# Thinning the semaphore waits of the expert feed-forward pipeline on the tensor, scalar and vector engines

A Trainium2 kernel in raw Bass, reviewed for correctness before it was run.

## The reference

~~~python
import numpy as np
import jax
import jax.numpy as jnp
def _softmax(x, axis=-1):
    return jax.nn.softmax(x, axis=axis)
def _gelu(x):
    return jax.nn.gelu(x, approximate=True)
def _silu(x):
    return jax.nn.silu(x)
def _sigmoid(x):
    return jax.nn.sigmoid(x)
def _layernorm(x, axis=-1, eps=1e-05):
    m = jnp.mean(x, axis=axis, keepdims=True)
    v = jnp.var(x, axis=axis, keepdims=True)
    return (x - m) / jnp.sqrt(v + eps)
def _scatter_add(tgt, idx, src, axis=0):
    return tgt.at[idx].add(src)
def _segment_sum(src, seg, n):
    return jax.ops.segment_sum(src, seg, n)
kernel_name = 'mk_adaln_d1_jaxref_r8_867e32'
def setup_inputs(seed: int=0):
    np.random.seed(seed)
    _w = jnp.asarray
    def _L0_attn_setup():
        import jax, jax.numpy as jnp
        import numpy as np
        import math
        D_MODEL = 128
        NUM_HEADS = 16
        D_K = D_MODEL // NUM_HEADS
        B, S = (2, 256)
        def _linear_weight(key, out_f, in_f):
            return jax.random.normal(key, (out_f, in_f), jnp.float32) * math.sqrt(2.0 / in_f)
        key = jax.random.key(seed)
        ks = jax.random.split(key, 5)
        x = jax.random.normal(ks[0], (B, S, D_MODEL), jnp.float32)
        return {'x': x, 'Wq': _linear_weight(ks[1], D_MODEL, D_MODEL), 'bq': jnp.zeros((D_MODEL,), jnp.float32), 'Wk': _linear_weight(ks[2], D_MODEL, D_MODEL), 'bk': jnp.zeros((D_MODEL,), jnp.float32), 'Wv': _linear_weight(ks[3], D_MODEL, D_MODEL), 'bv': jnp.zeros((D_MODEL,), jnp.float32), 'Wo': _linear_weight(ks[4], D_MODEL, D_MODEL), 'bo': jnp.zeros((D_MODEL,), jnp.float32)}
    _L0_attn_in = _L0_attn_setup()
    def _L0_ffn_setup():
        import jax, jax.numpy as jnp
        import numpy as np
        B, T, E = (2, 256, 128)
        NEXP, TOPK, INTER = (8, 2, 176)
        key = jax.random.key(seed)
        ks = jax.random.split(key, 5)
        s = 0.02
        return {'x': jax.random.normal(ks[0], (B, T, E), dtype=jnp.float32), 'gate_w': jax.random.normal(ks[1], (NEXP, E), dtype=jnp.float32) * s, 'wg': jax.random.normal(ks[2], (NEXP, INTER, E), dtype=jnp.float32) * s, 'wu': jax.random.normal(ks[3], (NEXP, INTER, E), dtype=jnp.float32) * s, 'wd': jax.random.normal(ks[4], (NEXP, E, INTER), dtype=jnp.float32) * s}
    _L0_ffn_in = _L0_ffn_setup()
    _L0_c = _w((lambda *s: np.random.randn(*s).astype(np.float32) * 0.05)(16, 128))
    _L0_wmod = _w((lambda *s: np.random.randn(*s).astype(np.float32) * 0.05)(128, 6 * 128) * 128 ** (-0.5))
    _d = {'L0_attn_x': _L0_attn_in['x'], 'L0_attn_Wq': _L0_attn_in['Wq'], 'L0_attn_bq': _L0_attn_in['bq'], 'L0_attn_Wk': _L0_attn_in['Wk'], 'L0_attn_bk': _L0_attn_in['bk'], 'L0_attn_Wv': _L0_attn_in['Wv'], 'L0_attn_bv': _L0_attn_in['bv'], 'L0_attn_Wo': _L0_attn_in['Wo'], 'L0_attn_bo': _L0_attn_in['bo'], 'L0_ffn_gate_w': _L0_ffn_in['gate_w'], 'L0_ffn_wg': _L0_ffn_in['wg'], 'L0_ffn_wu': _L0_ffn_in['wu'], 'L0_ffn_wd': _L0_ffn_in['wd'], 'L0_c': _L0_c, 'L0_wmod': _L0_wmod}
    _x0 = _d['L0_attn_x']
    _d['L0_attn_x'] = jax.random.normal(jax.random.fold_in(jax.random.key(seed), 1), (16, 512, 128), dtype=_x0.dtype)
    del _x0
    return _d
def reference(L0_attn_x, L0_attn_Wq, L0_attn_bq, L0_attn_Wk, L0_attn_bk, L0_attn_Wv, L0_attn_bv, L0_attn_Wo, L0_attn_bo, L0_ffn_gate_w, L0_ffn_wg, L0_ffn_wu, L0_ffn_wd, L0_c, L0_wmod):
    def _L0_attn_ref(x, Wq, bq, Wk, bk, Wv, bv, Wo, bo):
        import jax, jax.numpy as jnp
        import numpy as np
        import math
        D_MODEL = 128
        NUM_HEADS = 16
        D_K = D_MODEL // NUM_HEADS
        B, S = (2, 256)
        def _linear_weight(key, out_f, in_f):
            return jax.random.normal(key, (out_f, in_f), jnp.float32) * math.sqrt(2.0 / in_f)
        b, s, _ = x.shape
        q = jnp.einsum('bsd,ed->bse', x, Wq) + bq
        k = jnp.einsum('bsd,ed->bse', x, Wk) + bk
        v = jnp.einsum('bsd,ed->bse', x, Wv) + bv
        q = q.reshape(b, s, NUM_HEADS, D_K).transpose(0, 2, 1, 3)
        k = k.reshape(b, s, NUM_HEADS, D_K).transpose(0, 2, 1, 3)
        v = v.reshape(b, s, NUM_HEADS, D_K).transpose(0, 2, 1, 3)
        scores = jnp.einsum('bhqd,bhkd->bhqk', q, k) / math.sqrt(D_K)
        attn = jax.nn.softmax(scores, axis=-1)
        out = jnp.einsum('bhqk,bhkd->bhqd', attn, v)
        out = out.transpose(0, 2, 1, 3).reshape(b, s, D_MODEL)
        return jnp.einsum('bsd,ed->bse', out, Wo) + bo
    def _L0_ffn_ref(x, gate_w, wg, wu, wd):
        import jax, jax.numpy as jnp
        import numpy as np
        B, T, E = (2, 256, 128)
        NEXP, TOPK, INTER = (8, 2, 176)
        scores = jnp.einsum('btd,ed->bte', x, gate_w)
        topk_scores, topk_idx = jax.lax.top_k(scores, TOPK)
        topk_probs = jax.nn.softmax(topk_scores, axis=-1)
        onehot = jax.nn.one_hot(topk_idx, NEXP, dtype=x.dtype)
        gating = jnp.sum(onehot * topk_probs[..., None], axis=-2)
        g = jnp.einsum('btd,eid->btei', x, wg)
        u = jnp.einsum('btd,eid->btei', x, wu)
        h = jax.nn.silu(g) * u
        expert_out = jnp.einsum('btei,edi->bted', h, wd)
        y = jnp.sum(gating[..., None] * expert_out, axis=-2)
        return y
    x = L0_attn_x
    mod = (_silu(L0_c) @ L0_wmod).reshape(L0_c.shape[0], 6, 1, -1)
    sa, ca, ga, sb, cb, gb = (mod[:, 0], mod[:, 1], mod[:, 2], mod[:, 3], mod[:, 4], mod[:, 5])
    ga = (2 * (ga >= 0) - 1) * jnp.maximum(jnp.abs(ga), 0.25)
    gb = (2 * (gb >= 0) - 1) * jnp.maximum(jnp.abs(gb), 0.25)
    h = _layernorm(x, axis=-1) * (1 + ca) + sa
    x = x + ga * _L0_attn_ref(h, L0_attn_Wq, L0_attn_bq, L0_attn_Wk, L0_attn_bk, L0_attn_Wv, L0_attn_bv, L0_attn_Wo, L0_attn_bo)
    h = _layernorm(x, axis=-1) * (1 + cb) + sb
    x = x + gb * _L0_ffn_ref(h, L0_ffn_gate_w, L0_ffn_wg, L0_ffn_wu, L0_ffn_wd)
    return x
_drawn_inputs = setup_inputs
def setup_inputs(seed=0):
    import zlib
    import numpy as np
    out = dict(_drawn_inputs(seed))
    spreads = {'L0_attn_bq': (0.0, 0.687),
     'L0_attn_bk': (0.0, 0.8),
     'L0_attn_bv': (0.0, 0.1),
     'L0_attn_bo': (0.0, 0.327)}
    factors = {'L0_ffn_gate_w': 8.0, 'L0_ffn_wg': 8.0, 'L0_ffn_wu': 8.0, 'L0_ffn_wd': 8.0}
    for name, (base, spread) in spreads.items():
        noise = np.random.default_rng([zlib.crc32(name.encode()), seed]).standard_normal(out[name].shape)
        drawn = base * np.exp(spread * noise) if base else spread * noise
        out[name] = jnp.asarray(drawn.astype(out[name].dtype))
    for name, factor in factors.items():
        out[name] = (out[name] * factor).astype(out[name].dtype)
    return out
~~~

## The kernel before

This version passed the check below.

Parts that the change does not touch are left out, as marked.

~~~python
import math
from contextlib import ExitStack
import concourse.bass as bass
import numpy as np
from concourse import mybir
F32 = mybir.dt.float32
BF16 = mybir.dt.bfloat16
I32 = mybir.dt.int32
U32 = mybir.dt.uint32
ALU = mybir.AluOpType
ACT = mybir.ActivationFunctionType
AX = mybir.AxisListType
P = 128
NB, S, D = 16, 512, 128
NH, DK = 16, 8
NE, INTER = 8, 176
QT = S // P
NT = NB * QT
HID = NE * INTER
NC = HID // P
HALF = INTER // 2
EPS = 1e-5
SCALE = 1.0 / math.sqrt(DK)
PAIRS = NH // 2
GROUP = 4
NG = NH // GROUP
NS = NB * NG
TERMS = 6
SIDE = 64
STACK = TERMS * DK
SHIFT = SIDE - 2
assert SIDE % DK == 0 and TERMS <= SIDE // DK - 2
VW = 32
STACK_DMAS = TERMS
PRM = 12
RSTD, NMR, CA, SA, GA, GABO = 0, 4, 8, 9, 10, 11
PV_BANK, MISC_BANK = 6, 7
XT_BANK, GU_BANK, HT_BANK, Y_BANK = 0, 1, 3, 4
SCORE_BANK, EXP_BANK = 0, 3
STEPS = NH * QT // 2
AHEAD_STEPS = 16
SBB = 8
NSB = NB // SBB
FULL = SBB * QT
REGION = FULL + 1
REGIONS = NE + 1
TILES = 2 * SBB * QT + NE
X_ROWS = NSB * REGIONS * REGION * P
XW = D + 2
BLANKS = 2 * NSB * NE
Y_ROWS = 2 * NB * S + BLANKS * P
NTILE = NSB * TILES
PAIR = 2 * TILES // SBB
NPAIR = NTILE // PAIR
SLOTS = 18
AHEAD = 8
LAG = SBB // 2
PADDED = -(-PAIR // 4) * 4
PACK, ID_BITS = 6, 3
PACKS = PAIR // PACK
assert PAIR % PACK == 0 and NE == 1 << ID_BITS
ROW_C, ROW_S, ROW_KEEP, ROW_AT, ROW_BASE, ROW_G = (sum((D, D, 1, 1, NE)[:i]) for i in range(6))
ROW_N = ROW_G + D
MAP_TILE, MAP_TRI, MAP_THR, MAP_FILL, MAP_PACK, MAP_N = (sum((TILES, NE * NE, FULL, NSB * NE, TILES)[:i]) for i in range(6))
MAP_STEPS = 16
ROOT_SEED = float(0x5F3759DF)
LATE = ([(NB, k) for k in range(GROUP, NH)] + [(NB + 1, 2)] + [None] * 4 + [(NB + 1, 3), None]
        + [(NB + 1, k) for k in range(6, NH)] + [None, None, (NB + 2, 2)])
LATE_PAIRS = 3
NORM_AT, PLACE_AT = LATE.index((NB, 12)) + 1, (LATE.index((NB + 1, 2)) + 1, LATE.index((NB + 2, 2)) + 1)
POOL_O, POOL_ROWS, POOL_PLACE = 0, 0, (LATE.index((NB + 1, 2)) + 1, LATE.index((NB + 2, 2)) + 3)
COUNT_AT = (NB - 1, 0)
MAP_BURST = 3
NORM_STEPS, ROUTE_STEPS, PLACE_STEPS = 5, 17, 10
# ... lines 75 to 83 left out
def batch_of(n, d):
    return n if d is None else d * 2 + n
def along(eng, sem, f, q, d):
    v = f(q) if d is None else d * (f(q + 1) - f(q)) + f(q)
    if not isinstance(v, int) or v > 0:
# ... lines 89 to 109 left out
def adaln_block(nc, x, Wq, bq, Wk, bk, Wv, bv, Wo, bo, gate_w, wg, wu, wd, c, wmod,
                ident_c, tri_c, rank_c, slots_c, map_c, place_c, out):
    with ExitStack() as ctx:
        def sb(name, shape, dt=F32):
            return ctx.enter_context(nc.sbuf_tensor(name, shape, dt))
        def sem(name):
            return ctx.enter_context(nc.semaphore(name))
        prm_d = nc.dram_tensor("prm_d", [NB, P, PRM], F32, kind="Internal").ap()
        row_d = nc.dram_tensor("row_d", [NB, ROW_N], F32, kind="Internal").ap()
        xs_d = nc.dram_tensor("xs_d", [X_ROWS, XW], F32, kind="Internal").ap()
        ys_d = nc.dram_tensor("ys_d", [Y_ROWS, D], F32, kind="Internal").ap()
        x1_d = nc.dram_tensor("x1_d", [NB, S, D], F32, kind="Internal").ap()
# ... lines 122 to 244 left out
        ps = ctx.enter_context(nc.psum_tensor("ps", [P, 8, S], F32))
# ... lines 246 to 301 left out
        xt_ready = sem("xt_ready")
        xt_taken = sem("xt_taken")
        gu_ready = sem("gu_ready")
        silu_done = sem("silu_done")
        hid_ready = sem("hid_ready")
        hidt_ready = sem("hidt_ready")
        hidt_taken = sem("hidt_taken")
        y_ready = sem("y_ready")
        y_taken = sem("y_taken")
        sums_loaded = [sem(f"sums_loaded{i}") for i in range(2)]
# ... lines 312 to 318 left out
        N_CONSTS, N_MORE = 12, 5
        EARLY = NB // 4
        PART_OF = ((0, 1, 2, 0, 1, 0), (0, 1, 2, 1, 2, 2))
        SETUP_W, SETUP_GC, SETUP_MOD, SETUP_MOD2, SETUP_FFN = range(5)
        FFN_GROUPS = ([(w, c0, min(4, NC - c0), P) for w in range(2) for c0 in range(0, NC, 4)]
                      + [(2, c0, 4, HALF) for c0 in range(0, 2 * NE, 4)])
        N_SETUP = SETUP_FFN + len(FFN_GROUPS)
        FIRST, LOOP = 4, (NB - 6) // 2
# ... lines 327 to 330 left out
        LAST_BY_PE = (1, 2, 3, 5, 6, 7)
# ... lines 332 to 347 left out
        def _(sp):
# ... lines 349 to 484 left out
            def load_tile(m, q, d, row):
                along(sp, y_stored[m % SLOTS], lambda q: 16 * ((PAIR * q + m) // SLOTS), q, d)
                sp.dma_start(x_in[m % SLOTS], xs_d[bass.ds(row, P), :]).then_inc(x_loaded[m % SLOTS], 16)
            def results(n, d, v):
                return rows_by_four(ys_d[bass.ds(n * S + v * NB * S if d is None else d * (2 * S) + (n * S + v * NB * S), S), :])
            def load_sums(j, q, d):
                along(sp, out_stored[j], lambda q: 16 * (q - LAG), q, d)
                n = 2 * (q - LAG) + j
                b = n if d is None else d * 2 + n
# ... lines 494 to 497 left out
            def store_out(j, q, d):
                along(sp, sum_step[j], lambda q: 6 * (q - LAG + 1), q, d)
                n = 2 * (q - LAG) + j
                b = n if d is None else d * 2 + n
# ... lines 502 to 523 left out
            OPEN_AT = divmod(TILES - AHEAD, PAIR)
            FILL_AT = [(LATE_PAIRS - 1, 8), (LATE_PAIRS - 1, 13)]
            LOAD_AT = [SLOTS - AHEAD, SLOTS - AHEAD + 1]
# ... lines 527 to 565 left out
        def _(pe):
# ... lines 567 to 665 left out
                        if looks:
                            if k == 8 and half == 0:
                                for i in range(2):
                                    wait(pe, stacked[i], lambda b: 16 * STACK_DMAS * (b + 2), b, d)
                            wait(pe, maxes_done, lambda b: 2 * (STEPS * b + step + AHEAD_STEPS) - 1, b, d)
                            for side in range(2):
                                rows = slice(SIDE * side, SIDE * side + SHIFT)
                                mm = pe.matmul(ps[:, bank_of(SCORE_BANK, side, step), :], q_st[bs % 2][rows, js, P * t:P * (t + 1)],
                                               k_st[bs % 2][rows, js, :], start=True, stop=True)
                            mm.then_inc(scores_ready, 1)
                        if exps:
                            if hh == 0 and half == 0:
                                wait(pe, shift_stacked, lambda b: 32 * (NG * b + g + 1), b, d)
                            wait(pe, exps_done, lambda b: 2 * (STEPS * b + step) - 1, b, d)
                            for side in range(2):
                                rows = slice(SIDE * side, SIDE * side + SHIFT + 2)
                                mm = pe.matmul(ps[:, bank_of(EXP_BANK, side, step), :], k_st[b % 2][rows, j, P * t:P * (t + 1)],
                                               q_st[b % 2][rows, j, :], start=True, stop=True)
                            mm.then_inc(st_ready, 1)
                        if half:
                            weigh_values(b, g, hh, d)
                        misc_steps(b, k, half, d)
            def weigh_values(b, g, hh, d):
                s = NG * b + g
                if 0 <= s - 1 < NS:
                    gp, bp = (g - 1) % NG, b + (g - 1) // NG
                    if hh == 0:
                        wait(pe, exps_done, lambda b: 4 * GROUP * (NG * b + g), b, d)
                        wait(pe, pv_taken, lambda b: NG * b + g - 1, b, d)
                        if gp == 0:
                            wait(pe, misc_drained, lambda b: at["v", b] + 1, b, d)
                    for i in range(GROUP):
                        mm = pe.matmul(ps[VW * i:VW * (i + 1), PV_BANK, :], v_aug[bp % 2][:, hh, GROUP * gp + i, :],
                                       probs[:, gp % 2, i, S * hh:S * (hh + 1)], start=(hh == 0), stop=(hh == QT - 1))
                    if hh == QT - 1:
                        mm.then_inc(pv_ready, 1)
            def batch(b, d=None):
                for k in range(NH):
                    slot(b, k, d)
            def count_tokens(i):
                pe.wait_ge(map_step, MAP_STEPS * i + 1)
                pe.matmul(misc[0:1, 0:NE], ones[:, :], counts, start=True, stop=True).then_inc(counts_summed, 1)
            misc_step("hT", 0, 0, None)
            misc_step("q", 0, 0, None)
            misc_step("k", 0, 0, None)
            ffn_weights()
            pe.wait_ge(setup_drained, N_SETUP)
            pe.wait_ge(fills_done, 7)
            pe.wait_ge(more_loaded, 16 * N_MORE)
            for b in range(-1, FIRST):
                batch(b)
            with pe.Fori(0, LOOP) as d:
                batch(FIRST, d)
                batch(FIRST + 1, d)
            for b in range(FIRST + 2 * LOOP, NB - 1):
                batch(b)
            batch(NB - 1)
            for k in range(GROUP):
                slot(NB, k)
            pe.wait_ge(map_step, MAP_STEPS)
            pe.wait_ge(exps_done, 2 * STEPS * NB)
            def turn_rows(m, q, d):
                along(pe, x_loaded[m % SLOTS], lambda q: 16 * ((PAIR * q + m) // SLOTS + 1), q, d)
                along(pe, xt_taken, lambda q: PAIR * q + m, q, d)
                pe.transpose(ps[:, XT_BANK, 0:P], x_in[m % SLOTS][:, 0:D], ident[:, :]).then_inc(xt_ready, 1)
            def up(m, q, d, e):
                along(pe, xt_taken, lambda q: PAIR * q + m + 1, q, d)
                along(pe, hid_ready, lambda q: PAIR * q + m - 1, q, d)
                pe.matmul(ps[:, GU_BANK + m % 2, 0:2 * INTER].rearrange("p (a h) -> p a h", a=2), x_t[m % 2],
                          wgu_t[:, :, :, :].rearrange("p a c h -> p a (c h)")[:, :, bass.ds(e * INTER, INTER)],
                          start=True, stop=True).then_inc(gu_ready, 1)
            def turn_hidden(m, q, d):
                along(pe, hid_ready, lambda q: PAIR * q + m + 1, q, d)
                along(pe, hidt_taken, lambda q: PAIR * q + m, q, d)
                for i in range(2):
                    mm = pe.transpose(ps[0:HALF, HT_BANK, P * i:P * (i + 1)], hid[m % 2][:, HALF * i:HALF * (i + 1)],
                                      ident[:, :])
                mm.then_inc(hidt_ready, 1)
            def down(m, q, d, e):
                along(pe, hidt_taken, lambda q: PAIR * q + m + 1, q, d)
                along(pe, y_taken, lambda q: PAIR * q + m - 1, q, d)
                for i in range(2):
                    mm = pe.matmul(ps[:, Y_BANK + m % 2, 0:D], hid_t[m % 2][:, P * i:P * (i + 1)],
                                   wd_t[:, bass.ds(e * 2 + i, 1), :].rearrange("p a d -> p (a d)"),
                                   start=(i == 0), stop=(i == 1))
                mm.then_inc(y_ready, 1)
            def pair(q, d=None):
                at_pack = slice(PACKS * (q + 1) - 1, PACKS * (q + 1) + 3) if d is None else bass.ds(d * PACKS + (PACKS * (q + 1) - 1), 4)
                packs = nc.values_load_multi_w_load_instructions(
                    tile_experts[:, at_pack], engines=[mybir.EngineType.PE], min_val=0, max_val=NE ** PACK - 1,
                    skip_runtime_bounds_check_because="a sum of PACK ids below NE, each times another power of NE")[1]
                experts = {}
                def unpack(m):
                    experts[m] = nc.snap((packs[1 + m // PACK] >> (ID_BITS * (m % PACK))) & (NE - 1), engines=[mybir.EngineType.PE])
                if PAIR * q < NTILE:
                    unpack(0)
                for m in range(PAIR):
                    i = PAIR * q + m
                    if i < NTILE:
                        up(m, q, d, experts[m])
                    if i + 1 < NTILE:
                        turn_rows(m + 1, q, d)
                    if m == 0 and i:
                        unpack(-2)
                        unpack(-1)
                    if i < NTILE and m + 1 < PAIR:
                        unpack(m + 1)
                    if 0 <= i - 1 < NTILE:
                        turn_hidden(m - 1, q, d)
                    if 0 <= i - 2 < NTILE:
                        down(m - 2, q, d, experts[m - 2])
                    if i < len(LATE):
                        if LATE[i]:
                            slot(*LATE[i])
                    elif i == len(LATE):
                        count_tokens(NSB - 1)
            turn_rows(0, 0, None)
            for q in range(LATE_PAIRS):
                pair(q)
            for q in range(LATE_PAIRS, LAG):
                pair(q)
            pe.wait_ge(map_step, MAP_STEPS * NSB)
            for q in range(LAG, NPAIR + 1):
                pair(q)
            for i in LAST_BY_PE:
                pe.wait_ge(last_loaded[i], 48)
                pe.matmul(ps[:, i, :], ident[:, :], y_last[i][:, 0:S], start=True, stop=False)
                pe.matmul(ps[:, i, :], ident[:, :], y_last[i][:, S:2 * S], start=False, stop=True).then_inc(last_step[i], 1)
        @block.scalar
        def _(act):
            act.wait_ge(consts_loaded, 16 * N_CONSTS)
            act.activation(c_silu[:, :], c_nat[:, :], ACT.Silu).then_inc(c_ready, 1)
            act.copy(b_perm[:, :].rearrange("p (h e j) -> p j h e", h=2, e=DK),
                     b_nat[0:2, :].rearrange("p (j h e) -> p j h e", h=2, e=DK)).then_inc(c_ready, 1)
            act.wait_ge(setup_filled, SETUP_W + 1)
            bank = ps[:, SETUP_W % 2, :]
            for i in range(2):
                act.copy(w_t[:, i, :].rearrange("p (h e j) -> p j h e", h=2, e=DK),
                         bank[:, P * i:P * (i + 1)].rearrange("p (j h e) -> p j h e", h=2, e=DK))
            act.copy(w_t[:, 2:4, :].rearrange("p a d -> p (a d)"), bank[:, 2 * P:4 * P]).then_inc(setup_drained, 1)
            act.wait_ge(setup_filled, SETUP_GC + 1)
            bank = ps[:, SETUP_GC % 2, :]
            act.copy(gw_t[:, :], bank[:, 0:NE])
# ... lines 809 to 841 left out
                elif kind == "h2T":
                    ins = act.copy(h2_t[:, :], misc)
                elif kind == "y":
                    wait(act, xr_loaded, lambda n: 32 * (n + 1), n, d)
                    ins = act.activation(z[:, :], misc, ACT.Identity, scale=prm_t[:, GA:GA + 1], bias=prm_t[:, GABO:GABO + 1])
                ins.then_inc(misc_drained, 1)
            def group_drain(kind, n, g, d):
                wait(act, misc_filled, lambda n: at[kind, NG * n + g] + 1, n, d)
                if kind == "shift":
                    wait(act, shift_ready, lambda n: NG * n + g - 1, n, d)
                    ins = act.activation(shift_n[g % 2][:, :], misc[0:4 * QT, 0:P], ACT.Identity, scale=-1.0)
                else:
                    wait(act, o_ready, lambda n: NG * n + g - 1, n, d)
                    ins = act.copy(o_s[g % 2][:, :, :, :],
                                   misc.rearrange("p (t i e) -> p t i e", t=QT, i=GROUP)[:, :, :, 0:DK + 1])
                ins.then_inc(misc_drained, 1)
            def slot(b, k, d=None):
                    g, hh = divmod(k, GROUP)
                    s = NG * b + g
                    for half in range(2):
                        t, step = 2 * (hh % 2) + half, 2 * k + half
                        if hh == 0 and half == 0 and 0 <= s - 2 < NS:
                            wait(act, pv_ready, lambda b: NG * b + g - 1, b, d)
                            if s - 4 >= 0:
                                wait(act, misc_filled, lambda b: at["o", NG * b + g - 4] + 1, b, d)
                            act.copy(o_aug[g % 2][:, :], ps[:, PV_BANK, :]).then_inc(pv_taken, 1)
                        if 0 <= s < NS:
                            pair_at = 2 * (hh // 2)
                            wait(act, st_ready, lambda b: STEPS * b + step + 1, b, d)
                            for side in range(2):
                                act.activation(probs[:, g % 2, pair_at + side, S * t:S * (t + 1)],
                                               ps[:, bank_of(EXP_BANK, side, step), :], ACT.Exp, scale=SCALE).then_inc(exps_done, 1)
                        other = misc_at(b, k, half)
                        if other and other[0] in ("hT", "q", "k", "v", "oT", "y", "h2T"):
                            misc_drain(*other, d)
                        elif other and other[0] in ("shift", "o"):
                            group_drain(other[0], other[1] // NG, other[1] % NG, d)
                    if k == 14 and 0 <= b - 2 < NB:
                        wait(act, route_step, lambda b: ROUTE_STEPS * (b - 2) + 14, b, d)
                        wait(act, place_step, lambda b: PLACE_STEPS * (b - 2), b, d)
                        act.activation(odds[:, 0, :], top[:, 3, :], ACT.Exp).then_inc(odds_ready, 1)
            def batch(b, d=None):
                for k in range(NH):
                    slot(b, k, d)
            normalise_first()
            misc_drain("hT", 0, None)
            misc_drain("q", 0, None)
            misc_drain("k", 0, None)
            ffn_weights()
            for b in range(-1, FIRST):
                batch(b)
            with act.Fori(0, LOOP) as d:
                batch(FIRST, d)
                batch(FIRST + 1, d)
            for b in range(FIRST + 2 * LOOP, NB):
                batch(b)
            for k in range(GROUP):
                slot(NB, k)
            def pair(q, d=None):
                for m in range(PAIR):
                    i = PAIR * q + m
                    if i + 1 < NTILE:
                        along(act, xt_ready, lambda q: PAIR * q + m + 2, q, d)
                        along(act, gu_ready, lambda q: PAIR * q + m, q, d)
                        act.copy(x_t[(m + 1) % 2], ps[:, XT_BANK, 0:P]).then_inc(xt_taken, 1)
                    if i < NTILE:
                        along(act, gu_ready, lambda q: PAIR * q + m + 1, q, d)
                        along(act, hid_ready, lambda q: PAIR * q + m - 1, q, d)
                        act.activation(silu[m % 2], ps[:, GU_BANK + m % 2, 0:INTER], ACT.Silu).then_inc(silu_done, 1)
                    if 0 <= i - 2 < NTILE:
                        along(act, y_ready, lambda q: PAIR * q + m - 1, q, d)
                        along(act, y_stored[(m - 2) % SLOTS], lambda q: 16 * ((PAIR * q + m - 2) // SLOTS), q, d)
                        act.activation(y_out[(m - 2) % SLOTS], ps[:, Y_BANK + m % 2, 0:D], ACT.Identity,
                                       scale=x_in[(m - 2) % SLOTS][:, D:D + 1]).then_inc(y_taken, 1)
                    if i < len(LATE) and LATE[i]:
                        slot(*LATE[i])
            act.wait_ge(xt_ready, 1)
            act.copy(x_t[0], ps[:, XT_BANK, 0:P]).then_inc(xt_taken, 1)
            for q in range(LATE_PAIRS):
                pair(q)
            for q in range(LATE_PAIRS, NPAIR + 1):
                pair(q)
        @block.vector
        def _(dve):
            steps = [0]
            def settled(ins):
                steps[0] += 1
                ins.then_inc(dve_step, 1)
                dve.wait_ge(dve_step, steps[0])
            def inverse_root(step, v, y, t):
                step(dve.tensor_scalar(y.bitcast(I32), v.bitcast(I32), -0.5, ROOT_SEED, ALU.mult, ALU.add))
                for _ in range(3):
                    step(dve.scalar_tensor_tensor(t, y, -0.5, y, ALU.mult, ALU.mult))
                    step(dve.tensor_tensor(t, t, v, ALU.mult))
                    step(dve.scalar_tensor_tensor(y, t, 1.5, y, ALU.add, ALU.mult))
            settled(dve.memset(before[:, :], 0.0))
            def moments(quarters):
                for q in quarters:
                    dve.wait_ge(x_all_loaded[q], 16)
                    for t in range(NT // 4 * q, NT // 4 * (q + 1)):
                        ins = dve.bn_stats(st6[:, t, :], x_all[:, t, :])
                    settled(ins)
                    for t in range(NT // 4 * q, NT // 4 * (q + 1)):
                        ins = dve.bn_aggr(mv[:, t, :], st6[:, t, :])
                settled(ins)
                tiles = slice(NT // 4 * quarters[0], NT // 4 * (quarters[-1] + 1))
                batches = slice(NB // 4 * quarters[0], NB // 4 * (quarters[-1] + 1))
                settled(dve.tensor_scalar(rs4[:, 0, tiles], mv[:, tiles, 1], EPS, None, ALU.add))
                inverse_root(settled, rs4[:, 0, tiles], rs4[:, 1, tiles], rs4[:, 2, tiles])
                rstd = rs4[:, 1, tiles].rearrange("p (b t) -> p b t", t=QT)
                settled(dve.tensor_copy(prm[:, batches, RSTD:RSTD + QT], rstd))
                return dve.scalar_tensor_tensor(prm[:, batches, NMR:NMR + QT],
                                                mv[:, tiles, 0].rearrange("p (b t) -> p b t", t=QT), -1.0, rstd, ALU.mult, ALU.mult)
            def away_from_zero(gate, scratch, to):
                sign, size, neg = scratch
                settled(dve.tensor_scalar(sign, gate, 0.0, 2.0, ALU.is_ge, ALU.mult))
                settled(dve.tensor_scalar(sign, sign, -1.0, None, ALU.add))
                settled(dve.tensor_scalar(neg, gate, -1.0, None, ALU.mult))
                settled(dve.tensor_tensor(size, neg, gate, ALU.max))
                settled(dve.tensor_scalar(size, size, 0.25, None, ALU.max))
                return dve.tensor_tensor(to, sign, size, ALU.mult)
            settled(moments([0]))
            dve.wait_ge(setup_drained, SETUP_MOD + 1)
            settled(dve.tensor_copy(prm[:, :, SA], mod[:, 0, :]))
            dve.tensor_scalar(prm[:, :, CA], mod[:, 1, :], 1.0, None, ALU.add).then_inc(prm_ready, 1)
            settled(away_from_zero(mod[:, 2, :], (gtmp[:, i, :] for i in range(3)), prm[:, :, GA]))
            dve.tensor_scalar(prm[:, :, GABO], prm[:, :, GA], bias[:, 3:4], None, ALU.mult).then_inc(prm_ready, 1)
            settled(moments([1, 2, 3]))
            dve.wait_ge(setup_drained, SETUP_MOD2 + 1)
            settled(dve.tensor_copy(row_s[:, ROW_S:ROW_S + D], mod_r[:, 0, :]))
            settled(dve.tensor_scalar(row_s[:, ROW_C:ROW_C + D], mod_r[:, 1, :], 1.0, None, ALU.add))
# ... lines 973 to 1036 left out
            BATCH_TILES = NH * QT
            STATS_AT = 11
            AGGR_AT = QT * (STATS_AT + 1)
            ROUTER_AT = ([BATCH_TILES + 27 + 2 * i for i in range(16)] + [BATCH_TILES + 61, BATCH_TILES + 62]
# ... lines 1041 to 1151 left out
            def sum_part(j, i, q, d):
# ... lines 1153 to 1155 left out
                if i == 0:
                    along(dve, sums_loaded[j], lambda q: 64 * (q - LAG + 1), q, d)
                if op:
                    along(dve, sum_step[j], lambda q: 6 * (q - LAG) + i - 1, q, d)
                if op == 0:
                    ins = dve.tensor_tensor(y, y, y_sum[j][:, S + half * S // 2:S + (half + 1) * S // 2], ALU.add)
# ... lines 1162 to 1164 left out
                    ins = dve.tensor_tensor(y, y, x1_l[j][:, own], ALU.add)
                ins.then_inc(sum_step[j], 1)
            def last_norm(part):
                n = NB - 1
                mean, var, rstd, tmp = mv_b[:, :, 0], ln2[:, 0, :], ln2[:, 1, :], ln2[:, 2, :]
                scale, shift_by = (row[n % 2][:, c0:c0 + D].unsqueeze(1).to_broadcast([P, QT, D]) for c0 in (ROW_C, ROW_S))
                to, again = (h2[n % 2][:, v, :, 0:D] for v in range(2))
                if part == 0:
                    dve.wait_ge(row_loaded[n % 2], 16 * (n // 2 + 1))
                    dve.wait_ge(scattered, 16 * 2 * QT * (n - 1))
                    dve.wait_ge(stats_ready, n + 1)
                    dve.wait_ge(ln2_step, NORM_STEPS * n)
                    dve.tensor_tensor(to, x1_s[:, :, :], mean.unsqueeze(2).to_broadcast([P, QT, D]), ALU.subtract).then_inc(ln2_step, 1)
                elif part == 1:
                    settled(dve.tensor_scalar(var, mv_b[:, :, 1], EPS, None, ALU.add))
                    settled(dve.tensor_scalar(rstd.bitcast(I32), var.bitcast(I32), -0.5, ROOT_SEED, ALU.mult, ALU.add))
                elif part in (2, 3, 4):
                    settled(dve.scalar_tensor_tensor(tmp, rstd, -0.5, rstd, ALU.mult, ALU.mult))
                    settled(dve.tensor_tensor(tmp, tmp, var, ALU.mult))
                    settled(dve.scalar_tensor_tensor(rstd, tmp, 1.5, rstd, ALU.add, ALU.mult))
                elif part == 5:
                    dve.wait_ge(ln2_step, NORM_STEPS * n + 1)
                    dve.tensor_tensor(to, to, rstd.unsqueeze(2).to_broadcast([P, QT, D]), ALU.mult).then_inc(ln2_step, 1)
                elif part == 6:
                    dve.wait_ge(ln2_step, NORM_STEPS * n + 2)
                    dve.tensor_tensor(to, to, scale, ALU.mult).then_inc(ln2_step, 1)
                elif part == 7:
                    dve.wait_ge(ln2_step, NORM_STEPS * n + 3)
                    dve.tensor_tensor(again, to, shift_by, ALU.add).then_inc(ln2_step, 1)
                elif part == 8:
                    dve.wait_ge(ln2_step, NORM_STEPS * n + 4)
                    dve.tensor_tensor(to, to, shift_by, ALU.add).then_inc(h2_ready, 1)
            def late_place(n, part):
                weight = h2[n % 2][:, :, :, D]
                if part == 0:
                    dve.wait_ge(misc_drained, at["where", n] + 1)
                    dve.wait_ge(place_step, PLACE_STEPS * n)
                    dve.tensor_tensor(spread[:, :, :].rearrange("p (v t) e -> p v t e", t=QT), chosen[:, :, :, :],
                                      route[:, 4:5, :, :].to_broadcast([P, 2, QT, NE]), ALU.mult).then_inc(place_step, 1)
                    dve.wait_ge(place_step, PLACE_STEPS * n + 1)
                    dve.tensor_tensor(halves[:, :, :], spread[:, :, 0:NE // 2], spread[:, :, NE // 2:NE], ALU.add).then_inc(place_step, 1)
                elif part == 1:
                    dve.wait_ge(place_step, PLACE_STEPS * n + 2)
                    dve.tensor_tensor(quarters[:, :, :], halves[:, :, 0:NE // 4], halves[:, :, NE // 4:NE // 2], ALU.add
                                      ).then_inc(place_step, 1)
                    dve.wait_ge(place_step, PLACE_STEPS * n + 3)
                    dve.tensor_tensor(rows_f[:, :], quarters[:, :, 0], quarters[:, :, 1], ALU.add).then_inc(place_step, 1)
                elif part == 2:
                    dve.wait_ge(route_step, ROUTE_STEPS * (n + 1))
                    dve.wait_ge(h2_ready, n + 1)
                    dve.tensor_tensor(weight[:, 0, :], odds[:, 2, :], one[:, :].to_broadcast([P, QT]), ALU.mult).then_inc(place_step, 1)
                    dve.tensor_tensor(weight[:, 1, :], odds[:, 0, :], odds[:, 2, :], ALU.mult).then_inc(place_step, 1)
                elif part == 3:
                    dve.tensor_tensor(with_n[:, :], before[:, :], chosen_n[:, :], ALU.add).then_inc(place_step, 1)
                    dve.wait_ge(place_step, PLACE_STEPS * n + 7)
                    dve.tensor_tensor(before[:, :], with_n[:, :], row[n % 2][:, ROW_KEEP:ROW_KEEP + 1].to_broadcast([P, NE]), ALU.mult
                                      ).then_inc(place_step, 1)
            SUM_AT = [PAIR - 8, PAIR - 7]
            def pair(q, d=None):
                for m in range(PAIR):
                    i = PAIR * q + m
                    if 0 <= i - 1 < NTILE:
                        along(dve, hidt_ready, lambda q: PAIR * q + m, q, d)
                        along(dve, y_ready, lambda q: PAIR * q + m - 2, q, d)
                        dve.tensor_copy(hid_t[(m - 1) % 2], ps[0:HALF, HT_BANK, 0:2 * P]).then_inc(hidt_taken, 1)
                    if i < NTILE:
                        along(dve, silu_done, lambda q: PAIR * q + m + 1, q, d)
                        along(dve, hidt_ready, lambda q: PAIR * q + m - 1, q, d)
                        dve.tensor_tensor(hid[m % 2], silu[m % 2], ps[:, GU_BANK + m % 2, INTER:2 * INTER], ALU.mult
                                          ).then_inc(hid_ready, 1)
                    if 0 <= i - NORM_AT < 9:
                        last_norm(i - NORM_AT)
                    for n, first in zip((NB - 2, NB - 1), PLACE_AT):
                        if 0 <= i - first < 4:
                            late_place(n, i - first)
                    late = i - len(LATE)
                    if late < 0:
                        if LATE[i]:
                            slot(*LATE[i])
                    elif late == 0:
                        make_map(NSB - 1, 0)
                    elif q < LATE_PAIRS:
                        for step in range(1 + MAP_BURST * (late - 1), min(1 + MAP_BURST * late, MAP_STEPS)):
                            make_map(NSB - 1, step)
                    if LAG <= q < NPAIR:
                        for j in range(2):
                            if 0 <= m - SUM_AT[j] < 6:
                                sum_part(j, m - SUM_AT[j], q, d)
            for q in range(LATE_PAIRS):
                pair(q)
            for q in range(LATE_PAIRS, NPAIR + 1):
                pair(q)
            for i in range(SBB):
                last_sum(dve, i)
        @block.gpsimd
        def _(pool):
            pool.memset(ones_rows, 1.0).then_inc(ones_ready, 1)
            pool.memset(one[:, :], 1.0).then_inc(one_ready, 1)
            pool.memset(blank[:, :], 0.0).then_inc(one_ready, 1)
            pool.memset(eps[:, :], EPS).then_inc(norm_consts, 1)
            pool.memset(minus_half[:, :], -0.5).then_inc(norm_consts, 1)
            pool.wait_ge(norm_consts, 2)
            pool.wait_ge(one_ready, 2)
            for i in range(2):
                pool.memset(v_aug[i][:, :, :, DK + 1:VW], 0.0).then_inc(fills_done, 1)
                pool.memset(v_aug[i][:, :, :, DK:DK + 1], 1.0).then_inc(fills_done, 1)
            for st in q_st + k_st:
                pool.memset(stack(st), 0.0).then_inc(stacks_cleared, 1)
            pool.wait_ge(consts_loaded, 16 * N_CONSTS)
            pool.memset(ones[:, :], 1.0).then_inc(fills_done, 1)
            pool.memset(onesb[:, :], 1.0).then_inc(fills_done, 1)
            pool.wait_ge(more_loaded, 16 * N_MORE)
            pool.tensor_copy(trib[:, :], tri[:, :]).then_inc(fills_done, 1)
            pool.tensor_copy(blank[:, XW - 1:].bitcast(U32), place[:, 2 * QT:]).then_inc(one_ready, 1)
            pool.tensor_copy(place_u[:, :], place[:, 0:2 * QT]).then_inc(one_ready, 1)
            def split(kind, n, d):
                i = 0 if kind == "q" else 1
                full, parts, high, mid, low = (q32, q_parts, 0, 1, 2) if kind == "q" else (k32, k_parts, 2, 1, 0)
                wait(pool, misc_drained, lambda n: at[kind, n] + 1, n, d)
                wait(pool, stacked[i], lambda n: 16 * STACK_DMAS * n, n, d)
                pool.tensor_tensor(parts[:, high, :], full[:, :], one[:, :].to_broadcast([P, S]), ALU.mult).then_inc(pool_step, 1)
                wait(pool, pool_step, lambda n: 6 * n + 3 * i + 1, n, d)
                pool.tensor_tensor(parts[:, mid, :], full[:, :], parts[:, high, :], ALU.subtract).then_inc(pool_step, 1)
                wait(pool, split_ready, lambda n: 2 * n + i, n, d)
                pool.tensor_tensor(rest[:, :], full[:, :], parts[:, high, :], ALU.subtract).then_inc(pool_step, 1)
                wait(pool, pool_step, lambda n: 6 * n + 3 * i + 3, n, d)
                pool.tensor_tensor(parts[:, low, :], rest[:, :], parts[:, mid, :], ALU.subtract).then_inc(split_ready, 1)
            def first_norm(n, d):
                rstd, nmr = (prm_a[:, c0:c0 + QT].unsqueeze(2).to_broadcast([P, QT, D]) for c0 in (RSTD, NMR))
                wait(pool, xa_loaded, lambda n: 32 * n, n, d)
                wait(pool, misc_filled, lambda n: at["hT", n - 1] + 1 if n else 0, n, d)
# ... lines 1296 to 1431 left out
_INS = ["L0_attn_x", "L0_attn_Wq", "L0_attn_bq", "L0_attn_Wk", "L0_attn_bk", "L0_attn_Wv", "L0_attn_bv",
# ... lines 1433 to 1448 left out
def kernel(**inputs):
# ... lines 1450 to 1454 left out
    args = [nc.dram_tensor(name, a.shape, mybir.dt.from_np(a.dtype), kind="ExternalInput").ap()
            for name, a in arrays.items()]
    args.append(nc.dram_tensor("out", (NB, S, D), F32, kind="ExternalOutput").ap())
# ... lines 1458 to 1461 left out
~~~

## The change

The expert feed-forward loop runs each tile through transpose, up-projection, SiLU, gating, a second transpose and down-projection, handed between PE, ACT and DVE by counting semaphores. The change drops six waits per tile that another wait already covers. The cover is either an earlier wait on the same engine, or a wait that the signalling engine made before it signalled. The sequencers then issue fewer instructions per tile, while the arithmetic, buffers and increments stay the same.

~~~diff
--- before.py
+++ after.py
@@ -725,9 +725,8 @@
             pe.wait_ge(map_step, MAP_STEPS)
             pe.wait_ge(exps_done, 2 * STEPS * NB)
             def turn_rows(m, q, d):
                 along(pe, x_loaded[m % SLOTS], lambda q: 16 * ((PAIR * q + m) // SLOTS + 1), q, d)
-                along(pe, xt_taken, lambda q: PAIR * q + m, q, d)
                 pe.transpose(ps[:, XT_BANK, 0:P], x_in[m % SLOTS][:, 0:D], ident[:, :]).then_inc(xt_ready, 1)
             def up(m, q, d, e):
                 along(pe, xt_taken, lambda q: PAIR * q + m + 1, q, d)
                 along(pe, hid_ready, lambda q: PAIR * q + m - 1, q, d)
@@ -741,9 +740,8 @@
                     mm = pe.transpose(ps[0:HALF, HT_BANK, P * i:P * (i + 1)], hid[m % 2][:, HALF * i:HALF * (i + 1)],
                                       ident[:, :])
                 mm.then_inc(hidt_ready, 1)
             def down(m, q, d, e):
-                along(pe, hidt_taken, lambda q: PAIR * q + m + 1, q, d)
                 along(pe, y_taken, lambda q: PAIR * q + m - 1, q, d)
                 for i in range(2):
                     mm = pe.matmul(ps[:, Y_BANK + m % 2, 0:D], hid_t[m % 2][:, P * i:P * (i + 1)],
                                    wd_t[:, bass.ds(e * 2 + i, 1), :].rearrange("p a d -> p (a d)"),
@@ -901,13 +899,11 @@
                 for m in range(PAIR):
                     i = PAIR * q + m
                     if i + 1 < NTILE:
                         along(act, xt_ready, lambda q: PAIR * q + m + 2, q, d)
-                        along(act, gu_ready, lambda q: PAIR * q + m, q, d)
                         act.copy(x_t[(m + 1) % 2], ps[:, XT_BANK, 0:P]).then_inc(xt_taken, 1)
                     if i < NTILE:
                         along(act, gu_ready, lambda q: PAIR * q + m + 1, q, d)
-                        along(act, hid_ready, lambda q: PAIR * q + m - 1, q, d)
                         act.activation(silu[m % 2], ps[:, GU_BANK + m % 2, 0:INTER], ACT.Silu).then_inc(silu_done, 1)
                     if 0 <= i - 2 < NTILE:
                         along(act, y_ready, lambda q: PAIR * q + m - 1, q, d)
                         along(act, y_stored[(m - 2) % SLOTS], lambda q: 16 * ((PAIR * q + m - 2) // SLOTS), q, d)
@@ -1224,13 +1220,11 @@
                 for m in range(PAIR):
                     i = PAIR * q + m
                     if 0 <= i - 1 < NTILE:
                         along(dve, hidt_ready, lambda q: PAIR * q + m, q, d)
-                        along(dve, y_ready, lambda q: PAIR * q + m - 2, q, d)
                         dve.tensor_copy(hid_t[(m - 1) % 2], ps[0:HALF, HT_BANK, 0:2 * P]).then_inc(hidt_taken, 1)
                     if i < NTILE:
                         along(dve, silu_done, lambda q: PAIR * q + m + 1, q, d)
-                        along(dve, hidt_ready, lambda q: PAIR * q + m - 1, q, d)
                         dve.tensor_tensor(hid[m % 2], silu[m % 2], ps[:, GU_BANK + m % 2, INTER:2 * INTER], ALU.mult
                                           ).then_inc(hid_ready, 1)
                     if 0 <= i - NORM_AT < 9:
                         last_norm(i - NORM_AT)
~~~

## The check

The check is the build for the chip, then a run in the instruction-level simulator with its race detector on. The run must end, and the outputs must be finite and agree with the reference within bounds. The ways it can end:

A. it passes
B. a data race: two accesses to the same memory (SBUF, PSUM or DRAM) that nothing orders, a PSUM bank conflict among them
C. a semaphore race: a wait that different increments can meet, or an increment or clear that is not ordered with a wait and can change what the wait sees
D. deadlock or hang: instructions wait on each other for ever, whether the build finds the cycle, the simulator stops, or the run times out
E. NaN or inf turns up in an output or on the way
F. wrong values: finite, but they differ from the reference by more than the check allows
G. a read of memory that was never written or still holds another tile's data, or an access out of bounds
H. the build refuses the kernel: no space, an operand or instruction that the hardware rules do not allow, or a check of the builder such as low-precision accumulation
I. the chip stops the program with an error

## The review, before the run

Constants: TILES = 72, NTILE = 144, PAIR = 18, NPAIR = 8. `pair(q)` runs for q = 0 to 8, so i runs from 0 to 161 and the pipeline drains in q = 8. Each removed wait needs a substitute at every i where its instruction is issued, the drain included.

**XT_BANK, `turn_rows(i+1)`.** The dropped wait was xt_taken >= i+1. In the same step `up(i)` comes first on PE and waits for xt_taken >= i+1. `turn_rows` needs i+1 < 144, so `up(i)` is always issued. The call before the loop needed 0. Safe.

**x_t, ACT copy for tile i+1.** It overwrites the slot that `up(i-1)` read, and the dropped wait was gu_ready >= i. ACT's own SiLU in step i-1 already waited for gu_ready >= i. Safe.

**silu[i%2], ACT.** Its previous reader is DVE's gating of tile i-2, hid_ready >= i-1. ACT still waits for gu_ready >= i+1. That increment comes from `up(i)`, which waits `along(pe, hid_ready, lambda q: PAIR * q + m - 1, q, d)`, the same value. The order is transitive. Safe.

**hid_t, DVE copy for tile i-1.** Its previous reader is `down(i-3)`, issued in PE step i-1. DVE waits for hidt_ready >= i, raised by `turn_hidden(i-1)` in PE step i, which is later in program order. The Trainium skill's TensorE page says matmuls start and complete in program order. The kernel relies on this already by putting `then_inc` only on the last of several matmuls. Safe.

**hid[i%2], DVE gating.** Its previous reader is `turn_hidden(i-2)`, hidt_ready >= i-1. The copy earlier in the same DVE step waits for hidt_ready >= i. Safe.

**hid_t, PE `down(i-2)`.** This is a read after write: DVE's `tensor_copy(hid_t[(m - 1) % 2], ...)` must finish before PE reads it. The dropped wait was hidt_taken >= i-1. The substitute is `turn_hidden(i-1)` just before it, which waits `along(pe, hidt_taken, lambda q: PAIR * q + m, q, d)`, called with m-1, hence i-1. The values match.

The guards differ, however. `turn_hidden` is issued under `0 <= i - 1 < NTILE`, up to i = 144. `down` is issued under `0 <= i - 2 < NTILE`, up to i = 145. The drain steps with numbers:

- i = 144: `turn_hidden(143)` waits for hid_ready >= 144 and hidt_taken >= 143. Then `down(142)` runs, covered.
- i = 145: no `up`, no `turn_rows`, no `turn_hidden`. `down(143)` waits only for y_taken >= 142.

`down(143)` needs hidt_taken >= 144, DVE's copy into `hid_t[1]` in DVE step 144. That copy starts only after hidt_ready reaches 144, which `turn_hidden(143)` raises one PE step earlier.

The remaining wait, y_taken >= 142, is met by ACT's `y_out` of tile 141 in ACT step 143. ACT's waits up to there reach back to gu_ready 144 and y_ready 142, hence to DVE work no later than the gating of tile 141. They do not reach DVE step 144. `unpack` and the loads of `tile_experts` sit before step 145 and involve no `hidt_taken`. The `LATE` slots ended long before.

So PE's read of `hid_t[1]` in `down(143)` and DVE's write of it are unordered. They also fall close together in time: after `turn_hidden(143)` PE has only the two matmuls of `down(142)` before it, while DVE is copying 256 columns out of PSUM. A read that wins takes tile 141's hidden values with tile 143's expert. The race detector should report the pair before any value comparison.

**Counts.** Increments are untouched, so no remaining wait becomes unreachable and no deadlock is added. Shapes, dtypes, PSUM banks and numerics are unchanged. `hid_t[1]` was written for tile 141, so no unwritten memory is read.

The place that deserves the least trust is `down` at the last tile, i = 145.

Chances: A 0.04, B 0.90, C 0.01, D 0.01, E 0.005, F 0.025, G 0.005, H 0.004, I 0.001.

Forecast: B

## The result

The version failed with a data race.

~~~text
RaceCondition: Single-core race (core 0)
WRITE(probs) without proper synchronization with prior op READ(probs) which is PE instruction #4819, but this WRITE is only synchronized with PE instructions through #4816.
Prior Instruction I-11006 :  PE Matmult out=[dt.float32@ps_set+2560:[[4096, 128], [1, 128]]] in=[dt.float32@wd_t_set:R[PE_tmp_11004][[2048, 88], [1, 128]], dt.float32@probs_set+3520:[[16384, 88], [1, 128]]] start_tensor_calc=True stop_tensor_calc=False tile_size=(128, 128) tile_position=(0, 0) 
Current Instruction I-16208 : DVE TensorCopy wait:S[hidt_ready]>=144 out=[dt.float32@probs_set+3520:[[16384, 88], [1, 256]]] in=[dt.float32@ps_set+1536:[[4096, 88], [1, 256]]]  update:S[hidt_taken]++1
~~~

## The repair

A later version passed the same check. Against the failing version:

~~~diff
--- before.py
+++ after.py
@@ -735,18 +735,20 @@
                           start=True, stop=True).then_inc(gu_ready, 1)
             def turn_hidden(m, q, d):
                 along(pe, hid_ready, lambda q: PAIR * q + m + 1, q, d)
                 along(pe, hidt_taken, lambda q: PAIR * q + m, q, d)
                 for i in range(2):
                     mm = pe.transpose(ps[0:HALF, HT_BANK, P * i:P * (i + 1)], hid[m % 2][:, HALF * i:HALF * (i + 1)],
                                       ident[:, :])
                 mm.then_inc(hidt_ready, 1)
             def down(m, q, d, e):
+                if PAIR * q + m == NTILE - 1:
+                    pe.wait_ge(hidt_taken, NTILE)
                 along(pe, y_taken, lambda q: PAIR * q + m - 1, q, d)
                 for i in range(2):
                     mm = pe.matmul(ps[:, Y_BANK + m % 2, 0:D], hid_t[m % 2][:, P * i:P * (i + 1)],
                                    wd_t[:, bass.ds(e * 2 + i, 1), :].rearrange("p a d -> p (a d)"),
                                    start=(i == 0), stop=(i == 1))
                 mm.then_inc(y_ready, 1)
             def pair(q, d=None):
                 at_pack = slice(PACKS * (q + 1) - 1, PACKS * (q + 1) + 3) if d is None else bass.ds(d * PACKS + (PACKS * (q + 1) - 1), 4)
                 packs = nc.values_load_multi_w_load_instructions(
~~~

## Why

**The fault.** `down` lost its own wait on `hidt_taken`, so `turn_hidden`'s wait is left to cover it. In PE step i, `turn_hidden(m - 1, q, d)` runs before `down(m - 2, q, d, experts[m - 2])` and waits for `hidt_taken` >= i-1. That is exactly the value `down` used to wait for.

The two calls have different guards. `if 0 <= i - 1 < NTILE:` ends at i = 144, while `if 0 <= i - 2 < NTILE:` ends at i = 145. In step 145, which is q = 8 and m = 1, PE issues the down-projection of tile 143 with no wait on `hidt_taken` >= 144.

**The message, counted out.**

- The current instruction is a DVE copy with `wait:S[hidt_ready]>=144`. From `lambda q: PAIR * q + m`, 144 is DVE step 144, so this is the copy of tile 143 into `hid_t[1]`.
- It reads `ps_set+1536`, which is 3 * 512, bank `HT_BANK`.
- The prior instruction writes `ps_set+2560`, which is 5 * 512, bank `Y_BANK + 1`, so its tile is odd. `start_tensor_calc=True stop_tensor_calc=False` marks it as the first of `down`'s two matmuls.
- Both instructions name `probs_set+3520`, so `hid_t[1]` lies in storage named `probs`. Its definition is left out.
- The copy is ordered after PE only as far as the signal it waits for, the second transpose of `turn_hidden(143)`. Taking that as #4816, the two matmuls of `down(142)` are #4817 and #4818, and the first matmul of `down(143)` is #4819. This assumes the numbers count these matmuls and nothing between them.
- `down(141)` reads the same slot but is issued in step 143, before that transpose, so it cannot be the unordered read.

The message lists the read as prior and the write as current. In that order the matmul would use what the slot held before, which is tile 141. The order the kernel needs is the reverse: copy first, then read.

**The repair.** It adds `if PAIR * q + m == NTILE - 1:` and `pe.wait_ge(hidt_taken, NTILE)` inside `down`. The call in step 145 passes m = -1 with q = 8, and 18 * 8 - 1 = 143, so the branch is taken there and nowhere else. PE's `pair` is always called without `d`, so `PAIR * q + m` is the tile's number.

DVE raises `hidt_taken` once per copy, over steps 1 to 144. The value 144 therefore means that tile 143's copy has completed, and PE now reads after it. This is a real ordering and does not merely silence the check.

It adds no deadlock: the kernel before, which passed, waited for the same value in this step. The copy needs `hidt_ready` >= 144, which PE raises in step 144, before the new wait in step 145.

**What has nothing to do with it.** The repair restores none of the other five removed waits, and the repaired version passed. `turn_rows`, ACT's copy and SiLU, and DVE's copy and gating multiply are therefore covered by the remaining waits and the engines' program order, as far as this check sees. For the other 143 tiles, `turn_hidden`'s wait covers `down`.

**Not settled.** No run shows output values from the failing version. Whether tile 143 carries any real row depends on map lines left out. Each half routes 8 * 512 * 2 = 8192 rows, which is 64 full tiles, and eight part-filled experts can raise that to at most 71. The 72nd tile would be padding if used tiles come first, but nothing shown proves that placement.

## On a chip

The race is real on a chip: the Trainium skill's page "Trainium Architecture — The Big Picture" says the engines run in parallel, are ordered only by semaphores, and that unsynchronised access to the same memory is a hazard. PE could multiply tile 141's hidden values, or a mix of old and new, with the weights of tile 143's expert. Whether the output would change depends on which access comes first and on whether the last tile holds real rows, which the lines left out decide; no chip run is shown.

## The review in hindsight

The review was right in letter, place and mechanism. The deciding step was to compare the range of the removed wait's user with the range of its substitute ("The guards differ, however") and then to write out steps 144 and 145. The tool's gap from #4816 to #4819 also fits its remark that PE has "only the two matmuls of `down(142)` before it".

One supporting statement is inexact. The review says ACT's waits reach back to "DVE work no later than the gating of tile 141". `y_ready` 142 is raised by `down(141)` in PE step 143, after `turn_hidden(142)` in that step has waited for `hid_ready` >= 143, so the chain reaches the gating of tile 142. PE has also waited for `hid_ready` >= 144 itself in step 144, which is DVE step 143. The nearest ordered DVE work is therefore one step before the copy. The conclusion holds, but by a narrower margin than the review stated.

The review framed the pair as a read after a write, and the tool reported a write after a read. These are the same unordered pair, met in the other order.

## What to carry to other kernels

When a wait is dropped because a neighbouring instruction's wait covers it, compare the guards of the two instructions as well as the values they wait for. In a software pipeline the stages end at different steps, so the substitute can be missing in the drain while it is exact everywhere else. Write out the first and last steps with numbers. Here the repaired version passed this check with one wait added on the uncovered step.
